# Selective-scan mixer, routed experts and causal attention layers over eight samples

A Trainium2 kernel in raw Bass, and a series of changes to it. Each change is traced through the code, then its result is given.

The kernel runs `B` = 8 laps, one sample per lap, with a front part (convolution and a 16-state selective scan) and a back part (a first routed expert stage, causal attention, and a second expert stage). PE does the matmuls into eight PSUM banks, ACT the table functions, DVE the scans and elementwise work, Pool some products and copies, and SP the DMAs. Each `Signal` is a semaphore that its producer raises a fixed number of times per lap, after a head start of one full lap, so that a wait on lap `b - 1` passes in lap 0. `wait(eng, sig, b, k)` blocks an engine until the k-th increment of lap `b`. Reuse of a buffer across engines is ordered by such counts.

## The inputs

The reference program's inputs, by name, type and shape:

~~~text
L0_attn_input_tensor: float32 [8, 512, 128]
L0_attn_in_proj_w: float32 [512, 128]
L0_attn_conv_w: float32 [256, 4]
L0_attn_conv_b: float32 [256]
L0_attn_x_proj_w: float32 [40, 256]
L0_attn_dt_proj_w: float32 [256, 8]
L0_attn_dt_proj_b: float32 [256]
L0_attn_A_log: float32 [256, 16]
L0_attn_D_skip: float32 [256]
L0_attn_out_proj_w: float32 [128, 256]
L0_attn_ln0_g: float32 [128]
L0_attn_ln0_b: float32 [128]
L0_attn_q_w: float32 [128, 128]
L0_attn_q_b: float32 [128]
L0_attn_k_w: float32 [128, 128]
L0_attn_k_b: float32 [128]
L0_attn_w_g: float32 [128, 1]
L0_attn_proj_w: float32 [128, 128]
L0_attn_proj_b: float32 [128]
L0_attn_fl_w: float32 [128, 128]
L0_attn_fl_b: float32 [128]
L0_attn_lni_g: float32 [128]
L0_attn_lni_b: float32 [128]
L0_attn_ln1_g: float32 [128]
L0_attn_ln1_b: float32 [128]
L0_attn_d1_w: float32 [512, 128]
L0_attn_d1_b: float32 [512]
L0_attn_d2_w: float32 [128, 512]
L0_attn_d2_b: float32 [128]
L0_attn_ln2_g: float32 [128]
L0_attn_ln2_b: float32 [128]
L0_ffn_W1: float32 [8, 128, 512]
L0_ffn_b1: float32 [8, 512]
L0_ffn_W2: float32 [8, 512, 128]
L0_ffn_b2: float32 [8, 128]
L0_ffn_Wr: float32 [128, 8]
L0_ffn_br: float32 [8]
L0_ffn_gamma: float32 [128]
L0_ffn_beta: float32 [128]
L1_attn_wq: float32 [1024, 128]
L1_attn_bq: float32 [1024]
L1_attn_wk: float32 [1024, 128]
L1_attn_bk: float32 [1024]
L1_attn_wv: float32 [1024, 128]
L1_attn_bv: float32 [1024]
L1_attn_wo: float32 [128, 1024]
L1_attn_bo: float32 [128]
L1_ffn_Wg: float32 [128, 8]
L1_ffn_bg: float32 [8]
L1_ffn_W1: float32 [8, 128, 512]
L1_ffn_W2: float32 [8, 512, 128]
L1_ffn_W3: float32 [8, 128, 512]
~~~

## The kernel

This version passes the check below. Parts that the changes do not touch are left out, as marked.

~~~python
from contextlib import ExitStack
import numpy as np
import concourse.bass as bass
from concourse import mybir
ALU = mybir.AluOpType
ACT = mybir.ActivationFunctionType
AX = mybir.AxisListType
F32 = mybir.dt.float32
BF16 = mybir.dt.bfloat16
U32 = mybir.dt.uint32
B, S, D = 8, 512, 128
P = 128
TILES = S // P
INNER = 2 * D
HALVES = INNER // P
STATES = 16
RANK = D // 16
TAPS = 4
PAD = TAPS - 1
HEADS, DK = 16, 64
PAIRS = HEADS // 2
EXPERTS = 8
HID = 4 * D
CHUNKS = HID // P
PICKS = 2
EXPERT_COLS = HID + CHUNKS * D + CHUNKS + 1
TINY = 1e-24
LIFT = float(2 ** 20)
MASKED = -1e30
VECS = {}
# ... lines 31 to 36 left out
N_VECS = sum(n for _, n in VECS.values())
WEIGHTS = {}
# ... lines 39 to 44 left out
N_WEIGHTS = sum(n for _, n in WEIGHTS.values())
class Signal:
    def __init__(self, ctx, nc, name, per, unit=1):
        self.sem, self.per, self.unit = ctx.enter_context(nc.semaphore(name)), per, unit
    def at(self, b, k=None):
        k = self.per if k is None else k
        return b * (self.per * self.unit) + (self.per + k) * self.unit
    def head_start(self, engine):
        engine.sem_inc(self.sem, self.per * self.unit)
class Norm:
    def __init__(self, ctx, nc, name, x, ready, mean, var, eps, centred, square, rstd):
        self.name, self.x, self.ready, self.mean, self.var, self.eps = name, x, ready, mean, var, eps
        self.centred, self.square, self.rstd = centred, square, rstd
# ... lines 58 to 62 left out
def build(nc, xT, weights, vecs, conv_rows, dt_w, a_log, moe_up, moe_gate, moe_down, experts,
          row_biases, cos, sin, identity, causal, row_of, in_u_w, outT):
    ctx = ExitStack()
    with ctx:
        def sb(name, shape, dt=F32):
            return ctx.enter_context(nc.sbuf_tensor(name, shape, dt))
        def signal(name, per=1, unit=1):
            return Signal(ctx, nc, name, per, unit)
        W = sb("W", [P, N_WEIGHTS])
        V_ = sb("V_", [P, N_VECS])
        def w(name, lo=0, n=P):
            at = WEIGHTS[name][0] + lo
            return W[:, at:at + n]
        def vec(name, k=0):
            at = VECS[name][0] + k
            return V_[:, at:at + 1]
# ... lines 79 to 96 left out
        X = sb("X", [P, S])
        XN = sb("XN", [P, PAD + S])
        xn = XN[:, PAD:PAD + S]
        US = sb("US", [P, HALVES, S])
        SR = sb("SR", [P, HALVES, S])
        DELTA = sb("DELTA", [P, HALVES, S])
        DU = sb("DU", [P, HALVES, S])
        DA = sb("DA", [P, 2, HALVES, S])
        D1 = sb("D1", [P, HALVES, S])
        HS = sb("HS", [P, HALVES, S])
        HC = sb("HC", [P, 2, HALVES, S])
        Y = sb("Y", [P, HALVES, S])
        S3 = sb("S3", [96, S], BF16)
        S3B = HC[0:96, 0, 0, :].bitcast(BF16)[:, 0:S]
        DT = HC[0:RANK, 0, 1, :]
# ... lines 112 to 115 left out
        XNB = sb("XNB", [P, S])
        X2 = sb("X2", [P, S])
        XN2 = sb("XN2", [P, S])
        EW = sb("EW", [P, PICKS, EXPERT_COLS])
        REG = sb("REG", [P, 20, S])
        def reg(k):
            return REG[:, k, :]
        CX, CSQ, CR, H, QP, KP, Q, RK, LNI = (reg(k) for k in range(9))
# ... lines 124 to 127 left out
        V = REG[:, 0:8, :].rearrange("p (t h) s -> p t (h s)", t=TILES)
        ROT, ROT2 = reg(8), reg(9)
        QK = REG[:, 10:14, :].rearrange("p (r a) s -> p r a s", r=2)
        PR = REG[:, 14:16, :]
        PT = REG[:, 16:18, :]
        O, OT = reg(18), reg(19)
        XS = REG[:, 8:10, :]
        SL = REG[:, 10:12, :]
        HH = REG[:, 12:15, :]
        small = sb("small", [P, 64])
        gate_s = reg(16)[:, 0:TILES * 64].rearrange("p (t c) -> p t c", t=TILES)
        gate_i = sb("gate_i", [P, TILES, 8], U32)
        pick_i = sb("pick_i", [1, 8], U32)
        maxes = sb("maxes", [P, 2, 8])
        rows = sb("rows", [P, 2, 8])
        FB, FC, FM = (ctx.enter_context(nc.psum_tensor(n, [P, S], F32)) for n in ("FB", "FC", "FM"))
        G = [ctx.enter_context(nc.psum_tensor(f"G{k}", [P, S], F32)) for k in range(5)]
        N_CONST = 15
        n_loads = 16 * N_CONST
        dve_passed, pool_passed, sp_passed = (ctx.enter_context(nc.semaphore(f"{e}_passed")) for e in ("dve", "pool", "sp"))
        s_const = ctx.enter_context(nc.semaphore("const_loaded"))
        s_made = ctx.enter_context(nc.semaphore("const_made"))
        s_alog = ctx.enter_context(nc.semaphore("alog_exp"))
        s_made_pool = ctx.enter_context(nc.semaphore("const_made_pool"))
        x_in = signal("x_in", 1, 16)
        xb_in = signal("xb_in", 1, 16)
        ew_in = [signal(f"ew_in{k}", 1, 16) for k in range(PICKS)]
        out_st = signal("out_st", 1, 16)
        xn_done = signal("xn_done")
        u_mm = signal("u_mm", 2)
        r_mm = signal("r_mm", 2)
        u_silu = signal("u_silu", 2)
        r_silu = signal("r_silu", 2)
        dt_mm, bc_mm = signal("dt_mm"), signal("bc_mm")
        dt_copy = signal("dt_copy")
        bc_split = signal("bc_split", 6)
        dp_mm = signal("dp_mm", 2)
        soft = signal("soft", 4)
        relu_d = signal("relu_d", 2)
        delta_d = signal("delta_d")
        wide_d = signal("wide_d", 3)
        du_d = signal("du_d")
        skip_y = signal("skip_y", 2)
        b_mm, c_mm = signal("b_mm", STATES), signal("c_mm", STATES)
        da_exp = signal("da_exp", 2 * STATES)
# ... lines 173 to 180 left out
        h_d = signal("h_d", 2)
        q_mm, k_mm = signal("q_mm"), signal("k_mm")
        qp_d, qsq_d, kp_d, ksq_d = signal("qp_d"), signal("qsq_d"), signal("kp_d"), signal("ksq_d")
        qss_mm, kss_mm = signal("qss_mm"), signal("kss_mm")
        qk_cl = signal("qk_cl", 2)
        qk_rs = signal("qk_rs", 4)
        qn_d = signal("qn_d")
        q_gelu = signal("q_gelu")
        qw_mm = signal("qw_mm")
        gu_d = signal("gu_d", 3)
        g_act = signal("g_act", 3)
        gk_d = signal("gk_d")
        proj_mm = signal("proj_mm")
        lni_d = signal("lni_d", 2)
        hsm_d = signal("hsm_d")
        fl_mm = signal("fl_mm")
        m1_d = signal("m1_d")
        h2_d = signal("h2_d", 2)
        d1_mm, d1_gelu = signal("d1_mm", CHUNKS), signal("d1_gelu", CHUNKS)
# ... lines 200 to 243 left out
        n0 = Norm(ctx, nc, "norm_0", M0[:, :], lambda b: (m0_d, b, 1), G[0], G[1], eps12, CX, CSQ, CR)
        ni = Norm(ctx, nc, "norm_i", H, lambda b: (h_d, b, 2), G[2], G[3], eps12, CX, CSQ, CR2)
        n_1 = Norm(ctx, nc, "norm_1", M1, lambda b: (m1_d, b, 1), G[2], G[3], eps12, CX, CSQ, CR)
        n_2 = Norm(ctx, nc, "norm_2", M2, lambda b: (m2_d, b, 1), G[0], G[1], eps12, CX, CSQ, CR)
        nf = Norm(ctx, nc, "norm_f", YF, lambda b: (yf_d, b, 5), G[0], G[1], eps5, CX, CSQ, CR)
        nx = Norm(ctx, nc, "norm_x2", X2[:, :], lambda b: (x2_d, b, 1), G[0], G[1], eps5, CX, CSQ, CR)
        norms = (n1, n0, ni, n_1, n_2, nf, nx)
        def wait(eng, sig, b, k=None):
            eng.wait_ge(sig.sem, sig.at(b, k))
        def wait_apart(eng, passed, sig, b, k=None):
            wait(eng, sig, b, k)
            eng.sem_inc(passed, 1)
        by_pe = [u_mm, r_mm, dt_mm, bc_mm, dp_mm, b_mm, c_mm, m_mm, q_mm, k_mm, qss_mm, kss_mm, qw_mm, proj_mm, fl_mm,
                 d1_mm, d2_mm, lg_mm, wb_mm, e1_mm, e2_mm, v_mm, pj_mm, sc_mm, pt_mm, pv_mm, ot_mm, wo_mm, gl_mm,
                 wt_mm, ug_mm, dn_mm] + [s for n in norms for s in (n.s_mean, n.s_var)]
        by_act = [u_silu, r_silu, soft, da_exp, qp_d, qsq_d, kp_d, ksq_d, qk_rs, q_gelu, g_act, d1_gelu, rt_act,
                  e1_gelu, v_copy, p_exp, pt_copy, ot_copy, gt_act, sl_act] + [s for n in norms for s in (n.s_square, n.s_rstd)]
        by_dve = [xn_done, dt_copy, bc_split, relu_d, delta_d, wide_d, db_mul, scan_d, hc_mul, m0_d, h_d, qk_cl, qn_d, gu_d,
                  gk_d, lni_d, hsm_d, m1_d, h2_d, m2_d, l0a_d, xm_d, rt_d, wb_d, yf_d, l0f_d, x2_d, xn2_d, rot_d,
                  mx_d, nm_d, rec_d, o_d, x3_d, gt_d, xs_d, hh_d, out_d] + [n.s_centred for n in norms]
        by_pool = [du_d, skip_y, y_add, y_gate, xnb_d, rope_d]
        by_sp = [x_in, xb_in, *ew_in, out_st, idx_rd]
        block = ctx.enter_context(nc.Block())
        def laps(eng, front, back, lap):
            front(0)
            with eng.Fori(0, B - 1) as b:
                lap(b)
            back(B - 1)
        @block.sync
        def _(sp):
            for s in by_sp:
                s.head_start(sp)
            for dst, src in ((W[:, :], weights), (V_[:, :], vecs), (dt_lhs[:, :], dt_w), (a_neg[:, :, :], a_log),
# ... lines 277 to 279 left out
                             (cos_t[:, :], cos), (sin_t[:, :], sin), (up_w[:, :, :], moe_up),
                             (gate_w[:, :, :], moe_gate), (down_w[:, :, :, :], moe_down)):
                sp.dma_start(dst, src).then_inc(s_const, 16)
            def load_x(b):
                wait(sp, n1.s_centred, b - 1)
                sp.dma_start(X[:, :], xT[b]).then_inc(x_in.sem, 16)
            def back(b):
                wait(sp, out_d, b - 1)
                sp.dma_start(XB, xT[b]).then_inc(xb_in.sem, 16)
                for k in range(PICKS):
                    wait_apart(sp, sp_passed, e2_mm, b - 1, k + 1)
                    wait(sp, e1_gelu, b - 1, CHUNKS * (k + 1))
                    wait_apart(sp, sp_passed, rt_d, b, 7)
                    e = sp.value_load(pick_i[0:1, k:k + 1], min_val=0, max_val=EXPERTS - 1)
                    sp.dma_start(EW[:, k, :], experts[bass.ds(e, 1), :, :].rearrange("a p c -> (a p) c")).then_inc(ew_in[k].sem, 16)
                sp.sem_inc(idx_rd.sem, 1)
                wait(sp, out_d, b)
                sp.dma_start(outT[b], TMP).then_inc(out_st.sem, 16)
            load_x(0)
            with sp.Fori(0, B - 1) as b:
                load_x(b + 1)
                back(b)
            back(B - 1)
            wait(sp, out_st, B - 1)
        @block.tensor
        def _(pe):
            for s in by_pe:
                s.head_start(pe)
            pe.wait_ge(s_const, n_loads)
            pe.wait_ge(s_made, 15)
            pe.wait_ge(s_made_pool, 1)
            def mean(n, b):
                sig, at, k = n.ready(b)
                wait(pe, sig, at, k)
                pe.matmul(n.mean[:, :], avg[:, :], n.x, start=True, stop=True).then_inc(n.s_mean.sem, 1)
            def var(n, b):
                wait(pe, n.s_square, b)
                pe.matmul(n.var[:, :], avg[:, :], n.square, start=True, stop=True).then_inc(n.s_var.sem, 1)
            def front_start(b):
                wait(pe, m0_d, b - 1)
                mean(n1, b)
                var(n1, b)
                wait(pe, xn_done, b)
                wait(pe, hc_mul, b - 1)
                for h, bank in ((0, FB), (1, FC)):
                    for tap in range(TAPS):
                        mm = pe.matmul(bank[:, :], conv_w[:, tap, h * P:(h + 1) * P], XN[:, tap:tap + S],
                                       start=tap == 0, stop=tap == TAPS - 1)
                    mm.then_inc(u_mm.sem, 1)
                wait(pe, n1.s_rstd, b)
                for h in range(HALVES):
                    if h:
                        wait(pe, r_silu, b, h)
                    pe.matmul(FM[:, :], w("in_res", h * P), xn, start=True, stop=True).then_inc(r_mm.sem, 1)
                wait(pe, u_silu, b)
                for h in range(HALVES):
                    mm = pe.matmul(FB[0:96, :], w("x_bc", h * 96, 96), US[:, h, :], start=h == 0, stop=h == 1)
                mm.then_inc(bc_mm.sem, 1)
                wait(pe, r_silu, b)
                for h in range(HALVES):
                    mm = pe.matmul(FM[0:RANK, :], w("x_dt", h * RANK, RANK), US[:, h, :], start=h == 0, stop=h == 1)
                mm.then_inc(dt_mm.sem, 1)
                wait(pe, dt_copy, b)
                pe.matmul(FC[:, :], dt_lhs[:, 0:P], DT, start=True, stop=True).then_inc(dp_mm.sem, 1)
                pe.matmul(FM[:, :], dt_lhs[:, P:INNER], DT, start=True, stop=True).then_inc(dp_mm.sem, 1)
                wait(pe, bc_split, b)
                wait(pe, soft, b, 2)
                wait(pe, relu_d, b)
            def front_step(b, n):
                if n:
                    wait(pe, db_mul, b, n)
                pe.matmul(FB[:, :], pick[:, n, :], S3[:, :], start=True, stop=True).then_inc(b_mm.sem, 1)
                if n:
                    wait(pe, hc_mul, b, n)
                pe.matmul(FC[:, :], pick[:, STATES + n, :], S3[:, :], start=True, stop=True).then_inc(c_mm.sem, 1)
            def front_end(b):
# ... lines 356 to 359 left out
            def back_start(b):
                wait(pe, out_d, b - 1)
                mean(n0, b)
                var(n0, b)
                wait(pe, xm_d, b)
                pe.matmul(G[4][0:1, 0:EXPERTS], small[:, 0:1], w("router", 0, EXPERTS), start=True, stop=True).then_inc(lg_mm.sem, 1)
                wait(pe, h_d, b)
                pe.matmul(G[0][:, :], w("q"), H, start=True, stop=True).then_inc(q_mm.sem, 1)
                pe.matmul(G[1][:, :], w("k"), H, start=True, stop=True).then_inc(k_mm.sem, 1)
                mean(ni, b)
                wait(pe, rt_d, b, 10)
                pe.matmul(G[4][:, 16:18], ones[0:1, :], small[0:1, 40:42], start=True, stop=True).then_inc(wb_mm.sem, 1)
                wait(pe, qsq_d, b)
                pe.matmul(G[3][:, :], ones[:, :], TMP, start=True, stop=True).then_inc(qss_mm.sem, 1)
                wait(pe, qk_cl, b, 1)
                wait(pe, ksq_d, b)
                pe.matmul(G[3][:, :], ones[:, :], M1, start=True, stop=True).then_inc(kss_mm.sem, 1)
                wait(pe, qk_cl, b, 2)
                var(ni, b)
                wait(pe, q_gelu, b)
# ... lines 380 to 396 left out
            def back_experts(b):
                wait(pe, n_2.s_rstd, b)
                for k in range(PICKS):
# ... lines 400 to 406 left out
                    for c in range(CHUNKS):
                        wait(pe, e1_gelu, b, k * CHUNKS + c + 1)
                        mm = pe.matmul(G[4][:, :], EW[:, k, HID + c * D:HID + (c + 1) * D], F1[:, c, :],
                                       start=c == 0, stop=c == CHUNKS - 1)
                    mm.then_inc(e2_mm.sem, 1)
                mean(nf, b)
                var(nf, b)
# ... lines 414 to 423 left out
            def back_pair(b, j):
                for a, name in enumerate(("wq", "wk")):
                    n = 4 * j + 2 * a
                    if a == 0:
                        if j == 0:
                            wait(pe, v_copy, b)
                        else:
                            wait(pe, p_exp, b, 8 * j)
                    else:
                        wait(pe, rot_d, b, n)
                    pe.matmul(G[0][:, :], w(name, j * P), XN2[:, :], start=True, stop=True).then_inc(pj_mm.sem, 1)
                    pe.matmul(G[1][:, :], w(name + "_swap", j * P), XN2[:, :], start=True, stop=True).then_inc(pj_mm.sem, 1)
                wait(pe, rot_d, b, 4 * j + 4)
                wait(pe, rope_d, b, 2 * j + 2)
                def score(i):
                    n, t, lo = 8 * j + i, i % TILES, (i // TILES) * DK
                    width = (t + 1) * P
                    if i >= 2:
                        wait(pe, p_exp, b, n - 1)
                    pe.matmul(G[i % 2][:, 0:width], QK[lo:lo + DK, j % 2, 0, t * P:(t + 1) * P],
                              QK[lo:lo + DK, j % 2, 1, 0:width], start=True, stop=False)
                    pe.matmul(G[i % 2][:, t * P:width], ident_bf[:, :], causal_bf[:, :], start=False, stop=True).then_inc(sc_mm.sem, 1)
                def turn(i):
                    n, t = 8 * j + i, i % TILES
                    wait(pe, p_exp, b, n + 1)
                    if n:
                        wait(pe, pt_copy, b, n)
                    if j and i == 0:
                        wait(pe, ot_copy, b, j)
                    for c in range(t + 1):
                        mm = pe.transpose(G[2][:, c * P:(c + 1) * P], PR[:, n % 2, c * P:(c + 1) * P], ident[:, :])
                    mm.then_inc(pt_mm.sem, 1)
                def values(i):
                    n, t, h = 8 * j + i, i % TILES, i // TILES
                    wait(pe, pt_copy, b, n + 1)
                    if i == 0 and j:
                        wait(pe, o_d, b, j)
                    col = t * P + h * DK
                    for c in range(t + 1):
                        mm = pe.matmul(G[3][:, col:col + DK], PT[:, n % 2, c * P:(c + 1) * P],
                                       V[:, c, j * P + h * DK:j * P + (h + 1) * DK], start=c == 0, stop=c == t)
                    mm.then_inc(pv_mm.sem, 1)
                n_sc = 2 * TILES
                score(0)
                score(1)
                for i in range(n_sc):
                    turn(i)
                    if i + 2 < n_sc:
                        score(i + 2)
                    values(i)
                wait(pe, o_d, b, j + 1)
                wait(pe, pt_copy, b, 8 * j + 8)
                for t in range(TILES):
                    mm = pe.transpose(G[2][:, t * P:(t + 1) * P], O[:, t * P:(t + 1) * P], ident[:, :])
                mm.then_inc(ot_mm.sem, 1)
                wait(pe, ot_copy, b, j + 1)
                pe.matmul(G[4][:, :], w("wo", j * D), OT, start=j == 0, stop=j == PAIRS - 1,
                          skip_group_check=True).then_inc(wo_mm.sem, 1)
            def back_gate(b):
# ... lines 483 to 485 left out
                wait(pe, x3_d, b)
                wait(pe, gt_d, b)
            def back_expert(b, e):
                first = 5 * e
                def ring(k):
                    return 2 * (k % 2)
# ... lines 492 to 517 left out
            def front(b):
                front_start(b)
                for n in range(STATES):
                    front_step(b, n)
                front_end(b)
# ... lines 523 to 542 left out
        def _(act):
            for s in by_act:
                s.head_start(act)
            act.wait_ge(s_const, n_loads)
            act.activation(a_neg[:, :, :], a_neg[:, :, :], ACT.Exp).then_inc(s_alog, 1)
            act.wait_ge(s_made, 15)
            def square(n, b):
                wait(act, n.s_centred, b)
                act.activation(n.square, n.centred, ACT.Square).then_inc(n.s_square.sem, 1)
# ... lines 552 to 556 left out
            def front_start(b):
                wait(act, y_add, b - 1)
                square(n1, b)
                rstd(n1, b)
                wait(act, y_gate, b - 1)
                for h, bank in ((0, FB), (1, FC)):
                    wait(act, u_mm, b, h + 1)
                    act.activation(US[:, h, :], bank[:, :], ACT.Silu, bias=vec("conv_b", h)).then_inc(u_silu.sem, 1)
                for h in range(HALVES):
                    wait(act, r_mm, b, h + 1)
                    act.activation(SR[:, h, :], FM[:, :], ACT.Silu).then_inc(r_silu.sem, 1)
                wait(act, scan_d, b - 1)
                for h, bank in ((0, FC), (1, FM)):
                    wait(act, dp_mm, b, h + 1)
                    act.activation(D1[:, h, :], bank[:, :], ACT.Abs, bias=vec("dt_b", h)).then_inc(soft.sem, 1)
                wait(act, soft, b, 2)
                act.activation(D1[:, :, :], D1[:, :, :], ACT.Exp, scale=-1.0).then_inc(soft.sem, 1)
                wait(act, wide_d, b, 2)
                act.activation(DELTA[:, :, :], DELTA[:, :, :], ACT.Ln).then_inc(soft.sem, 1)
                wait(act, delta_d, b)
            def front_step(b, n):
                if n >= 2:
                    wait(act, scan_d, b, n - 1)
                for h in range(HALVES):
                    act.activation(DA[:, n % 2, h, 1:S], DELTA[:, h, 1:S], ACT.Exp,
                                   scale=a_neg[:, h, n:n + 1]).then_inc(da_exp.sem, 1)
            def front_end(b):
                pass
            def back_start(b):
# ... lines 586 to 593 left out
                act.activation(M1, G[1][:, :], ACT.Square, bias=vec("k_b")).then_inc(ksq_d.sem, 1)
                wait(act, rt_d, b, 3)
                act.activation(small[0:1, 16:24], small[0:1, 8:16], ACT.Exp, bias=small[0:1, 5:6], accum_out=small[0:1, 6:7]).then_inc(rt_act.sem, 1)
                wait(act, rt_d, b, 8)
                act.activation(small[0:1, 38:40], small[0:1, 24:26], ACT.Exp, bias=small[0:1, 7:8], accum_out=small[0:1, 36:37]).then_inc(rt_act.sem, 1)
                for k, buf in ((0, CR), (1, RK)):
                    wait(act, qk_cl, b, k + 1)
                    act.activation(buf, buf, ACT.Ln, scale=LIFT).then_inc(qk_rs.sem, 1)
                    wait(act, qk_rs, b, 2 * k + 1)
                    act.activation(buf, buf, ACT.Exp, scale=-0.5, bias=lift_back[:, 0:1]).then_inc(qk_rs.sem, 1)
                square(ni, b)
                rstd(ni, b)
                wait(act, qn_d, b)
                act.activation(Q, CR, ACT.Gelu).then_inc(q_gelu.sem, 1)
                wait(act, gu_d, b, 1)
                act.activation(GK, G[4][:, :], ACT.Square, accum_out=small[:, 43:44]).then_inc(g_act.sem, 1)
                wait(act, gu_d, b, 2)
                act.activation(small[:, 45:46], small[:, 44:45], ACT.Ln, scale=LIFT).then_inc(g_act.sem, 1)
                wait(act, g_act, b, 2)
# ... lines 613 to 620 left out
            def back_experts(b):
                for k in range(PICKS):
                    for c in range(CHUNKS):
# ... lines 624 to 626 left out
                        elif c == 0:
                            wait(act, e2_mm, b, 1)
                        at = HID + CHUNKS * D + c
                        act.activation(F1[:, c, :], G[c][:, :], ACT.Gelu, bias=EW[:, k, at:at + 1]).then_inc(e1_gelu.sem, 1)
# ... lines 631 to 639 left out
            def back_pair(b, j):
                def weights_of(i):
                    n, t = 8 * j + i, i % TILES
                    width = (t + 1) * P
                    wait(act, nm_d, b, n + 1)
                    if n >= 2:
                        wait(act, pt_mm, b, n - 1)
                    act.activation(PR[:, n % 2, 0:width], G[i % 2][:, 0:width], ACT.Exp, scale=DK ** -0.5,
                                   bias=maxes[:, 1, i:i + 1], accum_out=rows[:, 0, i:i + 1]).then_inc(p_exp.sem, 1)
                def copy_turned(i):
                    n, t = 8 * j + i, i % TILES
                    width = (t + 1) * P
                    wait(act, pt_mm, b, n + 1)
                    if n >= 2:
                        wait(act, pv_mm, b, n - 1)
                    act.activation(PT[:, n % 2, 0:width], G[2][:, 0:width], ACT.Copy).then_inc(pt_copy.sem, 1)
                n_sc = 2 * TILES
                if j:
                    wait(act, rec_d, b, j)
                weights_of(0)
                for i in range(n_sc):
                    if i + 1 < n_sc:
                        weights_of(i + 1)
                    copy_turned(i)
                wait(act, ot_mm, b, j + 1)
                if j:
                    wait(act, wo_mm, b, j)
                act.activation(OT, G[2][:, :], ACT.Identity, bias=vec("bv", j)).then_inc(ot_copy.sem, 1)
            def back_gate(b):
                wait(act, gt_d, b, 7)
                act.activation(gate_s[:, :, 26:27], gate_s[:, :, 25:26], ACT.Exp).then_inc(gt_act.sem, 1)
            def back_expert(b, e):
# ... lines 672 to 678 left out
            def front(b):
                front_start(b)
                for n in range(STATES):
                    front_step(b, n)
                front_end(b)
# ... lines 684 to 700 left out
        def _(dve):
            for s in by_dve:
                s.head_start(dve)
            dve.wait_ge(s_const, n_loads)
            made = (lambda ins: ins.then_inc(s_made, 1))
            made(dve.memset(avg[:, :], 1.0 / P))
# ... lines 707 to 720 left out
            def centre(n, b):
                wait(dve, n.s_mean, b)
                dve.tensor_tensor(n.centred, n.x, n.mean[:, :], ALU.subtract).then_inc(n.s_centred.sem, 1)
# ... lines 724 to 728 left out
            def front_start(b):
                wait(dve, y_add, b - 1)
                centre(n1, b)
                wait(dve, n1.s_rstd, b)
                wait(dve, xnb_d, b - 1)
                dve.tensor_tensor(xn, n1.centred, n1.rstd, ALU.mult).then_inc(xn_done.sem, 1)
                wait(dve, c_mm, b - 1)
                wait(dve, bc_mm, b)
                dve.tensor_copy(S3[:, :], FB[0:96, :]).then_inc(bc_split.sem, 1)
                wait(dve, bc_split, b, 1)
                dve.tensor_tensor(R1, FB[0:96, :], S3[:, :], ALU.subtract).then_inc(bc_split.sem, 1)
                wait(dve, dt_mm, b)
                dve.tensor_copy(DT, FM[0:RANK, :]).then_inc(dt_copy.sem, 1)
                wait(dve, bc_split, b, 2)
                dve.tensor_copy(S3B, R1).then_inc(bc_split.sem, 1)
                wait(dve, bc_split, b, 3)
                dve.tensor_tensor(R1[64:96, :], R1[64:96, :], S3B[64:96, :], ALU.subtract).then_inc(bc_split.sem, 1)
                dve.tensor_copy(S3[32:64, :], S3B[32:64, :]).then_inc(bc_split.sem, 1)
                wait(dve, bc_split, b, 5)
                dve.tensor_copy(S3[64:96, :], R1[64:96, :]).then_inc(bc_split.sem, 1)
                for h, bank in ((0, FC), (1, FM)):
                    wait(dve, soft, b, h + 1)
                    dve.tensor_scalar(HS[:, h, :], bank[:, :], vec("dt_b", h), 0.0, ALU.add, ALU.max).then_inc(relu_d.sem, 1)
                wait(dve, soft, b, 3)
                dve.tensor_scalar(DELTA[:, :, :], D1[:, :, :], 1.0, None, ALU.add).then_inc(wide_d.sem, 1)
                wait(dve, wide_d, b, 1)
                dve.scalar_tensor_tensor(D1[:, :, :], DELTA[:, :, :], -1.0, D1[:, :, :], ALU.add, ALU.subtract).then_inc(wide_d.sem, 1)
                wait(dve, wide_d, b, 2)
                wait(dve, relu_d, b)
                dve.tensor_tensor(HS[:, :, :], HS[:, :, :], D1[:, :, :], ALU.subtract).then_inc(wide_d.sem, 1)
                wait(dve, soft, b, 4)
                wait(dve, wide_d, b, 3)
                dve.tensor_tensor(DELTA[:, :, :], HS[:, :, :], DELTA[:, :, :], ALU.add).then_inc(delta_d.sem, 1)
            def front_step(b, n):
                wait(dve, b_mm, b, n + 1)
                if n == 0:
                    wait(dve, du_d, b)
                    wait(dve, delta_d, b)
                dve.tensor_tensor(D1[:, :, :], DU[:, :, :], FB[:, :].unsqueeze(1).to_broadcast([P, HALVES, S]), ALU.mult).then_inc(db_mul.sem, 1)
                wait(dve, db_mul, b, n + 1)
                wait(dve, da_exp, b, 2 * n + 2)
                dve.tensor_tensor_scan(HS[:, :, :].rearrange("p h s -> p (h s)"), DA[:, n % 2, :, :].rearrange("p h s -> p (h s)"),
                                       D1[:, :, :].rearrange("p h s -> p (h s)"), 0.0, ALU.mult, ALU.add).then_inc(scan_d.sem, 1)
                wait(dve, scan_d, b, n + 1)
                wait(dve, c_mm, b, n + 1)
                if n >= 2:
                    wait(dve, y_add, b, n - 1)
                dve.tensor_tensor(HC[:, n % 2, :, :], HS[:, :, :], FC[:, :].unsqueeze(1).to_broadcast([P, HALVES, S]), ALU.mult).then_inc(hc_mul.sem, 1)
            def front_end(b):
                wait(dve, m_mm, b)
                dve.tensor_tensor(M0[:, :], xn, FM[:, :], ALU.add).then_inc(m0_d.sem, 1)
            def back_start(b):
                wait(dve, out_st, b - 1)
                centre(n0, b)
                wait(dve, xnb_d, b)
                dve.tensor_reduce(small[:, 1:2], XNB[:, :], AX.X, ALU.add).then_inc(xm_d.sem, 1)
                wait(dve, xm_d, b, 1)
                dve.tensor_scalar(small[:, 0:1], small[:, 1:2], 1.0 / S, None, ALU.mult).then_inc(xm_d.sem, 1)
                affine(n0, b, H, vec("ln0_g"), vec("ln0_b"), h_d)
                step = [0]
                def chain(ins):
                    step[0] += 1
                    ins.then_inc(rt_d.sem, 1)
                    wait_apart(dve, dve_passed, rt_d, b, step[0])
                wait(dve, lg_mm, b)
                chain(dve.tensor_tensor(small[0:1, 8:16], G[4][0:1, 0:8], row_bias[0:1, 0:8], ALU.add))
                chain(dve.tensor_reduce(small[0:1, 4:5], small[0:1, 8:16], AX.X, ALU.max))
                chain(dve.tensor_scalar(small[0:1, 5:6], small[0:1, 4:5], -1.0, None, ALU.mult))
                wait(dve, rt_act, b, 1)
                chain(dve.reciprocal(small[0:1, 3:4], small[0:1, 6:7]))
                chain(dve.tensor_scalar(small[0:1, 48:56], small[0:1, 16:24], small[0:1, 3:4], None, ALU.mult))
                wait_apart(dve, dve_passed, idx_rd, b - 1)
                chain(dve.max(small[0:1, 24:32], small[0:1, 48:56]))
                chain(dve.max_index(pick_i[0:1, :], small[0:1, 24:32], small[0:1, 48:56]))
                chain(dve.tensor_scalar(small[0:1, 7:8], small[0:1, 24:25], -1.0, None, ALU.mult))
                wait(dve, rt_act, b, 2)
                chain(dve.reciprocal(small[0:1, 37:38], small[0:1, 36:37]))
                chain(dve.tensor_scalar(small[0:1, 40:42], small[0:1, 38:40], small[0:1, 37:38], None, ALU.mult))
                wait(dve, wb_mm, b)
                dve.tensor_copy(small[:, 32:34], G[4][:, 16:18]).then_inc(wb_d.sem, 1)
                wait(dve, qss_mm, b)
                dve.tensor_scalar(CR, G[3][:, :], TINY, None, ALU.max).then_inc(qk_cl.sem, 1)
                wait(dve, kss_mm, b)
                dve.tensor_scalar(RK, G[3][:, :], TINY, None, ALU.max).then_inc(qk_cl.sem, 1)
                centre(ni, b)
                wait(dve, qk_rs, b, 2)
                wait(dve, qp_d, b)
                dve.tensor_tensor(CR, CR, QP, ALU.mult).then_inc(qn_d.sem, 1)
                affine(ni, b, LNI, vec("lni_g"), vec("lni_b"), lni_d)
                wait(dve, qw_mm, b)
                dve.tensor_tensor_reduce(out=YF, in0=Q, in1=G[4][:, :], scale=1.0, scalar=0.0, op0=ALU.mult, op1=ALU.add,
                                         accum_out=small[:, 42:43]).then_inc(gu_d.sem, 1)
                wait(dve, g_act, b, 1)
                dve.tensor_scalar(small[:, 44:45], small[:, 43:44], 1.0 / D, TINY, ALU.mult, ALU.max).then_inc(gu_d.sem, 1)
                wait(dve, g_act, b, 3)
                wait(dve, gu_d, b, 1)
                dve.tensor_scalar(small[:, 47:48], small[:, 42:43], float(D) ** -0.5, small[:, 46:47], ALU.mult, ALU.mult).then_inc(gu_d.sem, 1)
                wait(dve, gu_d, b, 3)
                wait(dve, kp_d, b)
                wait(dve, qk_rs, b, 4)
                dve.scalar_tensor_tensor(GK, KP, small[:, 47:48], RK, ALU.mult, ALU.mult).then_inc(gk_d.sem, 1)
                wait(dve, proj_mm, b)
                wait(dve, lni_d, b)
                dve.scalar_tensor_tensor(TMP, G[0][:, :], vec("proj_b"), LNI, ALU.add, ALU.mult).then_inc(hsm_d.sem, 1)
                wait(dve, fl_mm, b)
                dve.scalar_tensor_tensor(M1, G[1][:, :], vec("fl_b"), H, ALU.add, ALU.add).then_inc(m1_d.sem, 1)
                centre(n_1, b)
                affine(n_1, b, H2, vec("ln1_g"), vec("ln1_b"), h2_d)
                wait(dve, d2_mm, b)
                dve.scalar_tensor_tensor(M2, G[4][:, :], vec("d2_b"), H2, ALU.add, ALU.add).then_inc(m2_d.sem, 1)
# ... lines 839 to 843 left out
            def back_experts(b):
# ... lines 845 to 854 left out
                for k, wk in ((0, w0), (1, w1)):
                    wait(dve, e2_mm, b, k + 1)
                    wait(dve, yf_d, b, 3 + k)
                    dve.scalar_tensor_tensor(YF, G[4][:, :], wk, YF, ALU.mult, ALU.add).then_inc(yf_d.sem, 1)
# ... lines 859 to 865 left out
            def back_values(b):
                pass
            def back_pair(b, j):
                for a, name in enumerate(("bq", "bk")):
                    n = 4 * j + 2 * a
                    if n:
                        wait(dve, rope_d, b, n // 2)
                    wait(dve, pj_mm, b, n + 1)
                    dve.scalar_tensor_tensor(ROT, G[0][:, :], vec(name, j), cos_t[:, :], ALU.add, ALU.mult).then_inc(rot_d.sem, 1)
                    wait(dve, pj_mm, b, n + 2)
                    dve.scalar_tensor_tensor(ROT2, G[1][:, :], vec(name + "_swap", j), sin_t[:, :], ALU.add, ALU.mult).then_inc(rot_d.sem, 1)
                if j:
                    wait(dve, p_exp, b, 8 * j)
                for i in range(2 * TILES):
                    n, width = 8 * j + i, (i % TILES + 1) * P
                    wait(dve, sc_mm, b, n + 1)
                    dve.tensor_reduce(maxes[:, 0, i:i + 1], G[i % 2][:, 0:width], AX.X, ALU.max).then_inc(mx_d.sem, 1)
                    wait(dve, mx_d, b, n + 1)
                    dve.tensor_scalar(maxes[:, 1, i:i + 1], maxes[:, 0, i:i + 1], -DK ** -0.5, None, ALU.mult).then_inc(nm_d.sem, 1)
                wait(dve, p_exp, b, 8 * j + 8)
                dve.reciprocal(rows[:, 1, :], rows[:, 0, :]).then_inc(rec_d.sem, 1)
                wait(dve, rec_d, b, j + 1)
                wait(dve, pv_mm, b, 8 * j + 8)
                if j:
                    wait(dve, ot_mm, b, j)
                dve.tensor_tensor(O.rearrange("p (t h d) -> p t h d", t=TILES, h=2),
                                  G[3][:, :].rearrange("p (t h d) -> p t h d", t=TILES, h=2),
                                  rows[:, 1, :].rearrange("p (h t) -> p t h", h=2).unsqueeze(3).to_broadcast([P, TILES, 2, DK]),
                                  ALU.mult).then_inc(o_d.sem, 1)
            def back_gate(b):
                step = [0]
                def chain(ins):
                    step[0] += 1
                    ins.then_inc(gt_d.sem, 1)
                    wait_apart(dve, dve_passed, gt_d, b, step[0])
                gs = gate_s
                wait(dve, gl_mm, b)
                chain(dve.tensor_tensor(gs[:, :, 0:8], G[3][:, 0:32].rearrange("p (t e) -> p t e", e=8),
                                        row_bias[:, 8:16].unsqueeze(1).to_broadcast([P, TILES, 8]), ALU.add))
                for t in range(TILES):
                    dve.max(gs[:, t, 8:16], gs[:, t, 0:8]).then_inc(gt_d.sem, 1)
                step[0] += TILES
                wait_apart(dve, dve_passed, gt_d, b, step[0])
                for t in range(TILES):
                    ins = dve.max_index(gate_i[:, t, :], gs[:, t, 8:16], gs[:, t, 0:8])
                chain(ins)
                chain(dve.tensor_tensor(gs[:, :, 25:26], gs[:, :, 9:10], gs[:, :, 8:9], ALU.subtract))
                chain(dve.tensor_copy(gs[:, :, 16:24], gate_i[:, :, :]))
                wait(dve, gt_act, b)
                chain(dve.tensor_scalar(gs[:, :, 24:25], gs[:, :, 26:27], 1.0, None, ALU.add))
                chain(dve.reciprocal(gs[:, :, 27:28], gs[:, :, 24:25]))
                chain(dve.tensor_tensor(gs[:, :, 28:29], gs[:, :, 27:28], gs[:, :, 26:27], ALU.mult))
# ... lines 918 to 941 left out
            def back_end(b):
                wait(dve, dn_mm, b)
                wait(dve, x3_d, b)
                dve.tensor_tensor(TMP, X2[:, :], G[4][:, :], ALU.add).then_inc(out_d.sem, 1)
            def front(b):
                front_start(b)
                for n in range(STATES):
                    front_step(b, n)
                front_end(b)
# ... lines 951 to 967 left out
                    front_end(f)
            laps(dve, front, lap, lambda b: lap(b, b + 1))
        @block.gpsimd
        def _(pool):
            for s in by_pool:
                s.head_start(pool)
            pool.wait_ge(s_const, n_loads)
            pool.tensor_tensor(conv_w[:, TAPS - 1, :], conv_w[:, TAPS - 1, :], in_u, ALU.mult).then_inc(s_made_pool, 1)
            def front_start(b):
                wait_apart(pool, pool_passed, u_silu, b)
                for h in range(HALVES):
                    pool.tensor_scalar(Y[:, h, :], US[:, h, :], vec("D_skip", h), None, ALU.mult).then_inc(skip_y.sem, 1)
                wait(pool, delta_d, b)
                wait(pool, db_mul, b - 1)
                pool.tensor_tensor(DU[:, :, :], DELTA[:, :, :], US[:, :, :], ALU.mult).then_inc(du_d.sem, 1)
            def front_step(b, n):
                wait(pool, hc_mul, b, n + 1)
                if n == 0:
                    wait(pool, skip_y, b)
                else:
                    wait(pool, y_add, b, n)
                pool.tensor_tensor(Y[:, :, :], Y[:, :, :], HC[:, n % 2, :, :], ALU.add).then_inc(y_add.sem, 1)
            def front_end(b):
                wait(pool, y_add, b)
                wait(pool, r_silu, b)
                pool.tensor_tensor(Y[:, :, :], Y[:, :, :], SR[:, :, :], ALU.mult).then_inc(y_gate.sem, 1)
                wait(pool, yf_d, b - 1)
                wait_apart(pool, pool_passed, m0_d, b)
                pool.tensor_copy(XNB[:, :], xn).then_inc(xnb_d.sem, 1)
            def back_pair(b, j):
                for a in range(2):
                    n = 2 * j + a
                    wait(pool, rot_d, b, 2 * n + 2)
                    if j >= 2:
                        wait(pool, sc_mm, b, 8 * (j - 1))
                    pool.tensor_tensor(QK[:, j % 2, a, :], ROT, ROT2, ALU.add).then_inc(rope_d.sem, 1)
            def front(b):
                front_start(b)
                for n in range(STATES):
                    front_step(b, n)
                front_end(b)
# ... lines 1009 to 1020 left out
def lay_out(inputs):
    L0, L1 = "L0_attn_", "L1_attn_"
    g = {k: np.asarray(v) for k, v in inputs.items()}
    def stack_rows(t):
        n = t.shape[0] // P
        return t.reshape(n, P, -1).transpose(1, 0, 2).reshape(P, -1)
# ... lines 1027 to 1054 left out
    cos = np.tile(np.cos(angle), (2, 1)).astype(np.float32)
    sin = np.tile(np.sin(angle) * sign, (2, 1)).astype(np.float32)
# ... lines 1057 to 1068 left out
def program(shapes):
    import concourse.bacc as bacc
    nc = bacc.Bacc("TRN2", target_bir_lowering=False, num_devices=1)
    args = [nc.dram_tensor(k, s, F32, kind="ExternalInput").ap() for k, s in shapes.items()]
    out = nc.dram_tensor("outT", (B, D, S), F32, kind="ExternalOutput").ap()
# ... lines 1074 to 1082 left out
~~~

## The check

Each version is built for the chip and then run in the instruction-level simulator with its race detector on. The run must end, and the outputs must be finite and agree with the reference within bounds. A version can fail by a data race (a PSUM bank conflict among them), a semaphore race, a deadlock, NaN or inf, wrong values, a read of memory that it has not written, or a refusal by the build. The simulator fills memory that was never written with NaN and refuses most reads of bytes that still belong to an earlier tile.

## Change 1, to the kernel above

This one passes the check and is taken as given; a later change starts from it.

~~~diff
--- before.py
+++ after.py
@@ -897,7 +897,7 @@
                 def chain(ins):
                     step[0] += 1
                     ins.then_inc(gt_d.sem, 1)
-                    wait_apart(dve, dve_passed, gt_d, b, step[0])
+                    wait(dve, gt_d, b, step[0])
                 gs = gate_s
                 wait(dve, gl_mm, b)
                 chain(dve.tensor_tensor(gs[:, :, 0:8], G[3][:, 0:32].rearrange("p (t e) -> p t e", e=8),
@@ -905,7 +905,7 @@
                 for t in range(TILES):
                     dve.max(gs[:, t, 8:16], gs[:, t, 0:8]).then_inc(gt_d.sem, 1)
                 step[0] += TILES
-                wait_apart(dve, dve_passed, gt_d, b, step[0])
+                wait(dve, gt_d, b, step[0])
                 for t in range(TILES):
                     ins = dve.max_index(gate_i[:, t, :], gs[:, t, 8:16], gs[:, t, 0:8])
                 chain(ins)
~~~

## Change 2, on top of change 1

~~~diff
--- before.py
+++ after.py
@@ -142,9 +142,6 @@
         rows = sb("rows", [P, 2, 8])
         FB, FC, FM = (ctx.enter_context(nc.psum_tensor(n, [P, S], F32)) for n in ("FB", "FC", "FM"))
         G = [ctx.enter_context(nc.psum_tensor(f"G{k}", [P, S], F32)) for k in range(5)]
-        N_CONST = 15
-        n_loads = 16 * N_CONST
-        dve_passed, pool_passed, sp_passed = (ctx.enter_context(nc.semaphore(f"{e}_passed")) for e in ("dve", "pool", "sp"))
         s_const = ctx.enter_context(nc.semaphore("const_loaded"))
         s_made = ctx.enter_context(nc.semaphore("const_made"))
         s_alog = ctx.enter_context(nc.semaphore("alog_exp"))
@@ -160,7 +157,7 @@
         r_silu = signal("r_silu", 2)
         dt_mm, bc_mm = signal("dt_mm"), signal("bc_mm")
         dt_copy = signal("dt_copy")
-        bc_split = signal("bc_split", 6)
+        bc_split = signal("bc_split", 7)
         dp_mm = signal("dp_mm", 2)
         soft = signal("soft", 4)
         relu_d = signal("relu_d", 2)
@@ -187,7 +184,7 @@
         qn_d = signal("qn_d")
         q_gelu = signal("q_gelu")
         qw_mm = signal("qw_mm")
-        gu_d = signal("gu_d", 3)
+        gu_d = signal("gu_d", 4)
         g_act = signal("g_act", 3)
         gk_d = signal("gk_d")
         proj_mm = signal("proj_mm")
@@ -250,19 +247,18 @@
         norms = (n1, n0, ni, n_1, n_2, nf, nx)
         def wait(eng, sig, b, k=None):
             eng.wait_ge(sig.sem, sig.at(b, k))
-        def wait_apart(eng, passed, sig, b, k=None):
-            wait(eng, sig, b, k)
-            eng.sem_inc(passed, 1)
         by_pe = [u_mm, r_mm, dt_mm, bc_mm, dp_mm, b_mm, c_mm, m_mm, q_mm, k_mm, qss_mm, kss_mm, qw_mm, proj_mm, fl_mm,
                  d1_mm, d2_mm, lg_mm, wb_mm, e1_mm, e2_mm, v_mm, pj_mm, sc_mm, pt_mm, pv_mm, ot_mm, wo_mm, gl_mm,
                  wt_mm, ug_mm, dn_mm] + [s for n in norms for s in (n.s_mean, n.s_var)]
         by_act = [u_silu, r_silu, soft, da_exp, qp_d, qsq_d, kp_d, ksq_d, qk_rs, q_gelu, g_act, d1_gelu, rt_act,
                   e1_gelu, v_copy, p_exp, pt_copy, ot_copy, gt_act, sl_act] + [s for n in norms for s in (n.s_square, n.s_rstd)]
-        by_dve = [xn_done, dt_copy, bc_split, relu_d, delta_d, wide_d, db_mul, scan_d, hc_mul, m0_d, h_d, qk_cl, qn_d, gu_d,
+        by_dve = [xn_done, dt_copy, bc_split, relu_d, delta_d, db_mul, scan_d, hc_mul, m0_d, h_d, qk_cl, qn_d, gu_d,
                   gk_d, lni_d, hsm_d, m1_d, h2_d, m2_d, l0a_d, xm_d, rt_d, wb_d, yf_d, l0f_d, x2_d, xn2_d, rot_d,
                   mx_d, nm_d, rec_d, o_d, x3_d, gt_d, xs_d, hh_d, out_d] + [n.s_centred for n in norms]
         by_pool = [du_d, skip_y, y_add, y_gate, xnb_d, rope_d]
         by_sp = [x_in, xb_in, *ew_in, out_st, idx_rd]
+        N_CONST = 15
+        n_loads = 16 * N_CONST
         block = ctx.enter_context(nc.Block())
         def laps(eng, front, back, lap):
             front(0)
@@ -286,11 +282,11 @@
             def back(b):
                 wait(sp, out_d, b - 1)
                 sp.dma_start(XB, xT[b]).then_inc(xb_in.sem, 16)
+                wait(sp, rt_d, b, 7)
                 for k in range(PICKS):
-                    wait_apart(sp, sp_passed, e2_mm, b - 1, k + 1)
+                    e = sp.value_load(pick_i[0:1, k:k + 1], min_val=0, max_val=EXPERTS - 1)
+                    wait(sp, e2_mm, b - 1, k + 1)
                     wait(sp, e1_gelu, b - 1, CHUNKS * (k + 1))
-                    wait_apart(sp, sp_passed, rt_d, b, 7)
-                    e = sp.value_load(pick_i[0:1, k:k + 1], min_val=0, max_val=EXPERTS - 1)
                     sp.dma_start(EW[:, k, :], experts[bass.ds(e, 1), :, :].rearrange("a p c -> (a p) c")).then_inc(ew_in[k].sem, 16)
                 sp.sem_inc(idx_rd.sem, 1)
                 wait(sp, out_d, b)
@@ -746,6 +742,8 @@
                 dve.tensor_copy(S3[32:64, :], S3B[32:64, :]).then_inc(bc_split.sem, 1)
                 wait(dve, bc_split, b, 5)
                 dve.tensor_copy(S3[64:96, :], R1[64:96, :]).then_inc(bc_split.sem, 1)
+                wait(dve, bc_split, b, 6)
+                dve.engine_nop().then_inc(bc_split.sem, 1)
                 for h, bank in ((0, FC), (1, FM)):
                     wait(dve, soft, b, h + 1)
                     dve.tensor_scalar(HS[:, h, :], bank[:, :], vec("dt_b", h), 0.0, ALU.add, ALU.max).then_inc(relu_d.sem, 1)
@@ -789,7 +787,7 @@
                 def chain(ins):
                     step[0] += 1
                     ins.then_inc(rt_d.sem, 1)
-                    wait_apart(dve, dve_passed, rt_d, b, step[0])
+                    wait(dve, rt_d, b, step[0])
                 wait(dve, lg_mm, b)
                 chain(dve.tensor_tensor(small[0:1, 8:16], G[4][0:1, 0:8], row_bias[0:1, 0:8], ALU.add))
                 chain(dve.tensor_reduce(small[0:1, 4:5], small[0:1, 8:16], AX.X, ALU.max))
@@ -797,7 +795,7 @@
                 wait(dve, rt_act, b, 1)
                 chain(dve.reciprocal(small[0:1, 3:4], small[0:1, 6:7]))
                 chain(dve.tensor_scalar(small[0:1, 48:56], small[0:1, 16:24], small[0:1, 3:4], None, ALU.mult))
-                wait_apart(dve, dve_passed, idx_rd, b - 1)
+                wait(dve, idx_rd, b - 1)
                 chain(dve.max(small[0:1, 24:32], small[0:1, 48:56]))
                 chain(dve.max_index(pick_i[0:1, :], small[0:1, 24:32], small[0:1, 48:56]))
                 chain(dve.tensor_scalar(small[0:1, 7:8], small[0:1, 24:25], -1.0, None, ALU.mult))
@@ -826,6 +824,7 @@
                 wait(dve, gu_d, b, 3)
                 wait(dve, kp_d, b)
                 wait(dve, qk_rs, b, 4)
+                dve.engine_nop().then_inc(gu_d.sem, 1)
                 dve.scalar_tensor_tensor(GK, KP, small[:, 47:48], RK, ALU.mult, ALU.mult).then_inc(gk_d.sem, 1)
                 wait(dve, proj_mm, b)
                 wait(dve, lni_d, b)
@@ -974,7 +973,7 @@
             pool.wait_ge(s_const, n_loads)
             pool.tensor_tensor(conv_w[:, TAPS - 1, :], conv_w[:, TAPS - 1, :], in_u, ALU.mult).then_inc(s_made_pool, 1)
             def front_start(b):
-                wait_apart(pool, pool_passed, u_silu, b)
+                wait(pool, u_silu, b)
                 for h in range(HALVES):
                     pool.tensor_scalar(Y[:, h, :], US[:, h, :], vec("D_skip", h), None, ALU.mult).then_inc(skip_y.sem, 1)
                 wait(pool, delta_d, b)
@@ -992,7 +991,7 @@
                 wait(pool, r_silu, b)
                 pool.tensor_tensor(Y[:, :, :], Y[:, :, :], SR[:, :, :], ALU.mult).then_inc(y_gate.sem, 1)
                 wait(pool, yf_d, b - 1)
-                wait_apart(pool, pool_passed, m0_d, b)
+                wait(pool, m0_d, b)
                 pool.tensor_copy(XNB[:, :], xn).then_inc(xnb_d.sem, 1)
             def back_pair(b, j):
                 for a in range(2):
~~~

The change removes `wait_apart`, hoists SP's `rt_d` wait and `value_load`, adds an `engine_nop` counted on each of `bc_split` and `gu_d`, and takes `wide_d` out of `by_dve`. Two things are to be checked: whether `wide_d` reaches the counts that its waits in `front_start` name, and whether the increments of `bc_split` and `gu_d` in each lap match their new sizes.

`wide_d` is `signal("wide_d", 3)`, so `at(0, 1)` is 3 + 1 = 4 and `at(0, 2)` is 5. The 3 is the head start, which DVE gives only to members of `by_dve`, and `wide_d` is no longer in that list. In lap 0 the `tensor_scalar` into `DELTA` raises it from 0 to 1, and DVE then meets `wait(dve, wide_d, b, 1)`, which needs 4. The other two increments are DVE instructions behind that wait, so DVE waits on itself.

The other engines stop in turn. ACT needs 5 at `wait(act, wide_d, b, 2)`. Pool waits for `delta_d`. PE has the `soft` count of 2 that it asks for and both `relu_d` counts, so it issues step 0's two matmuls and parks for n = 1 at `wait(pe, db_mul, b, n)`. SP parks at `wait(sp, rt_d, b, 7)`. DVE owes all of these.

`bc_split` gets six counted instructions plus the `engine_nop`, seven in all, and `gu_d` gets three plus one, four in all. Both match their sizes. The kernel deadlocks in lap 0 on `wide_d`.

Verdict: it deadlocks.

Result: the version deadlocked.

~~~text
DeadlockException: Deadlock detected!
simulate(): machine quiescent with 53 timeline(s) still parked — deadlock:
  core 0 I-102: parked on SemWait { wait: SyncWait { sync_type: semaphore, id: 166, ant_name: Some("rt_d"), wait_mode: sem_ge_reg, wait_value: None, wait_reg: Some("SP_tmp_98") }, receive_overhead_ns: 0 }
  core 0 I-276: parked on DeviceAcquire { device: Engine { engine: PE, component: WAIT_STAGE }, role: OTHER, parts: DeviceParts { mask: 65535, mode: 0 } }
  core 0 I-276: parked on SemWait { wait: SyncWait { sync_type: semaphore, id: 128, ant_name: Some("db_mul"), wait_mode: sem_ge_imm, wait_value: Some(17), wait_reg: None }, receive_overhead_ns: 29 }
  core 0 I-278: parked on DeviceAcquire { device: Engine { engine: PE, component: WAIT_STAGE }, role: OTHER, parts: DeviceParts { mask: 65535, mode: 0 } }
[cut]
~~~

## Change 3, to the kernel above

This one passes the check and is taken as given; a later change starts from it.

~~~diff
--- before.py
+++ after.py
@@ -974,7 +974,7 @@
             pool.wait_ge(s_const, n_loads)
             pool.tensor_tensor(conv_w[:, TAPS - 1, :], conv_w[:, TAPS - 1, :], in_u, ALU.mult).then_inc(s_made_pool, 1)
             def front_start(b):
-                wait_apart(pool, pool_passed, u_silu, b)
+                wait(pool, u_silu, b)
                 for h in range(HALVES):
                     pool.tensor_scalar(Y[:, h, :], US[:, h, :], vec("D_skip", h), None, ALU.mult).then_inc(skip_y.sem, 1)
                 wait(pool, delta_d, b)
@@ -992,7 +992,7 @@
                 wait(pool, r_silu, b)
                 pool.tensor_tensor(Y[:, :, :], Y[:, :, :], SR[:, :, :], ALU.mult).then_inc(y_gate.sem, 1)
                 wait(pool, yf_d, b - 1)
-                wait_apart(pool, pool_passed, m0_d, b)
+                wait(pool, m0_d, b)
                 pool.tensor_copy(XNB[:, :], xn).then_inc(xnb_d.sem, 1)
             def back_pair(b, j):
                 for a in range(2):
~~~

## Change 4, to the kernel above

~~~diff
--- before.py
+++ after.py
@@ -263,6 +263,8 @@
                   mx_d, nm_d, rec_d, o_d, x3_d, gt_d, xs_d, hh_d, out_d] + [n.s_centred for n in norms]
         by_pool = [du_d, skip_y, y_add, y_gate, xnb_d, rope_d]
         by_sp = [x_in, xb_in, *ew_in, out_st, idx_rd]
+        N_CONST = 15
+        n_loads = 16 * N_CONST
         block = ctx.enter_context(nc.Block())
         def laps(eng, front, back, lap):
             front(0)
@@ -286,11 +288,11 @@
             def back(b):
                 wait(sp, out_d, b - 1)
                 sp.dma_start(XB, xT[b]).then_inc(xb_in.sem, 16)
+                wait(sp, rt_d, b, 7)
                 for k in range(PICKS):
-                    wait_apart(sp, sp_passed, e2_mm, b - 1, k + 1)
+                    e = sp.value_load(pick_i[0:1, k:k + 1], min_val=0, max_val=EXPERTS - 1)
+                    wait(sp, e2_mm, b - 1, k + 1)
                     wait(sp, e1_gelu, b - 1, CHUNKS * (k + 1))
-                    wait_apart(sp, sp_passed, rt_d, b, 7)
-                    e = sp.value_load(pick_i[0:1, k:k + 1], min_val=0, max_val=EXPERTS - 1)
                     sp.dma_start(EW[:, k, :], experts[bass.ds(e, 1), :, :].rearrange("a p c -> (a p) c")).then_inc(ew_in[k].sem, 16)
                 sp.sem_inc(idx_rd.sem, 1)
                 wait(sp, out_d, b)
~~~

The change gives SP's `back` one plain `rt_d` wait before the loop, puts each `value_load` ahead of the `e2_mm` and `e1_gelu` waits, and repeats the definitions of `N_CONST` and `n_loads`. Two things are to be checked: whether both `value_load` calls read `pick_i` after this lap's `max_index` and before the next, and whether `EW[:, k, :]` is rewritten only after its last readers.

`max_index` into `pick_i` is step 7 of the `rt_d` chain, and DVE waits for each step before the next. SP's single `wait(sp, rt_d, b, 7)` stands before the loop. The count never falls, so one wait covers both `value_load` calls. `sp.sem_inc(idx_rd.sem, 1)` comes after both copies, and each copy needs the `e` of its load. DVE waits for `idx_rd` of `b - 1` before step 6 of the next chain, so both loads read this lap's picks.

The copy into `EW[:, k, :]` still follows `wait(sp, e2_mm, b - 1, k + 1)` and `wait(sp, e1_gelu, b - 1, CHUNKS * (k + 1))`. The first count comes from the last matmul of pick k. By the Trainium skill's page "TensorE: Matmul & The Clock Gate", matmuls complete in program order, so PE's earlier reads of that slot are over too. The second count, 4 or 8, covers the four `Gelu` calls that read their bias from `EW[:, k, at:at + 1]`. The unchanged `wait(sp, out_d, b - 1)` at the top of `back` puts the copy after DVE's last step of that lap, so any read of the slot by DVE in `back_experts` is over as well. The repeated `N_CONST` and `n_loads` assign 15 and 240 again.

Verdict: it passes the check.

Result: the version passed the check.

## Change 5, on top of change 3

~~~diff
--- before.py
+++ after.py
@@ -142,9 +142,6 @@
         rows = sb("rows", [P, 2, 8])
         FB, FC, FM = (ctx.enter_context(nc.psum_tensor(n, [P, S], F32)) for n in ("FB", "FC", "FM"))
         G = [ctx.enter_context(nc.psum_tensor(f"G{k}", [P, S], F32)) for k in range(5)]
-        N_CONST = 15
-        n_loads = 16 * N_CONST
-        dve_passed, pool_passed, sp_passed = (ctx.enter_context(nc.semaphore(f"{e}_passed")) for e in ("dve", "pool", "sp"))
         s_const = ctx.enter_context(nc.semaphore("const_loaded"))
         s_made = ctx.enter_context(nc.semaphore("const_made"))
         s_alog = ctx.enter_context(nc.semaphore("alog_exp"))
@@ -160,7 +157,7 @@
         r_silu = signal("r_silu", 2)
         dt_mm, bc_mm = signal("dt_mm"), signal("bc_mm")
         dt_copy = signal("dt_copy")
-        bc_split = signal("bc_split", 6)
+        bc_split = signal("bc_split", 7)
         dp_mm = signal("dp_mm", 2)
         soft = signal("soft", 4)
         relu_d = signal("relu_d", 2)
@@ -187,7 +184,7 @@
         qn_d = signal("qn_d")
         q_gelu = signal("q_gelu")
         qw_mm = signal("qw_mm")
-        gu_d = signal("gu_d", 3)
+        gu_d = signal("gu_d", 4)
         g_act = signal("g_act", 3)
         gk_d = signal("gk_d")
         proj_mm = signal("proj_mm")
@@ -250,9 +247,6 @@
         norms = (n1, n0, ni, n_1, n_2, nf, nx)
         def wait(eng, sig, b, k=None):
             eng.wait_ge(sig.sem, sig.at(b, k))
-        def wait_apart(eng, passed, sig, b, k=None):
-            wait(eng, sig, b, k)
-            eng.sem_inc(passed, 1)
         by_pe = [u_mm, r_mm, dt_mm, bc_mm, dp_mm, b_mm, c_mm, m_mm, q_mm, k_mm, qss_mm, kss_mm, qw_mm, proj_mm, fl_mm,
                  d1_mm, d2_mm, lg_mm, wb_mm, e1_mm, e2_mm, v_mm, pj_mm, sc_mm, pt_mm, pv_mm, ot_mm, wo_mm, gl_mm,
                  wt_mm, ug_mm, dn_mm] + [s for n in norms for s in (n.s_mean, n.s_var)]
@@ -263,6 +257,8 @@
                   mx_d, nm_d, rec_d, o_d, x3_d, gt_d, xs_d, hh_d, out_d] + [n.s_centred for n in norms]
         by_pool = [du_d, skip_y, y_add, y_gate, xnb_d, rope_d]
         by_sp = [x_in, xb_in, *ew_in, out_st, idx_rd]
+        N_CONST = 15
+        n_loads = 16 * N_CONST
         block = ctx.enter_context(nc.Block())
         def laps(eng, front, back, lap):
             front(0)
@@ -286,11 +282,11 @@
             def back(b):
                 wait(sp, out_d, b - 1)
                 sp.dma_start(XB, xT[b]).then_inc(xb_in.sem, 16)
+                wait(sp, rt_d, b, 13)
                 for k in range(PICKS):
-                    wait_apart(sp, sp_passed, e2_mm, b - 1, k + 1)
+                    e = sp.value_load(pick_i[0:1, k:k + 1], min_val=0, max_val=EXPERTS - 1)
+                    wait(sp, e2_mm, b - 1, k + 1)
                     wait(sp, e1_gelu, b - 1, CHUNKS * (k + 1))
-                    wait_apart(sp, sp_passed, rt_d, b, 7)
-                    e = sp.value_load(pick_i[0:1, k:k + 1], min_val=0, max_val=EXPERTS - 1)
                     sp.dma_start(EW[:, k, :], experts[bass.ds(e, 1), :, :].rearrange("a p c -> (a p) c")).then_inc(ew_in[k].sem, 16)
                 sp.sem_inc(idx_rd.sem, 1)
                 wait(sp, out_d, b)
@@ -367,7 +363,7 @@
                 pe.matmul(G[0][:, :], w("q"), H, start=True, stop=True).then_inc(q_mm.sem, 1)
                 pe.matmul(G[1][:, :], w("k"), H, start=True, stop=True).then_inc(k_mm.sem, 1)
                 mean(ni, b)
-                wait(pe, rt_d, b, 10)
+                wait(pe, rt_d, b, 12)
                 pe.matmul(G[4][:, 16:18], ones[0:1, :], small[0:1, 40:42], start=True, stop=True).then_inc(wb_mm.sem, 1)
                 wait(pe, qsq_d, b)
                 pe.matmul(G[3][:, :], ones[:, :], TMP, start=True, stop=True).then_inc(qss_mm.sem, 1)
@@ -746,6 +742,8 @@
                 dve.tensor_copy(S3[32:64, :], S3B[32:64, :]).then_inc(bc_split.sem, 1)
                 wait(dve, bc_split, b, 5)
                 dve.tensor_copy(S3[64:96, :], R1[64:96, :]).then_inc(bc_split.sem, 1)
+                wait(dve, bc_split, b, 6)
+                dve.engine_nop().then_inc(bc_split.sem, 1)
                 for h, bank in ((0, FC), (1, FM)):
                     wait(dve, soft, b, h + 1)
                     dve.tensor_scalar(HS[:, h, :], bank[:, :], vec("dt_b", h), 0.0, ALU.add, ALU.max).then_inc(relu_d.sem, 1)
@@ -789,7 +787,7 @@
                 def chain(ins):
                     step[0] += 1
                     ins.then_inc(rt_d.sem, 1)
-                    wait_apart(dve, dve_passed, rt_d, b, step[0])
+                    wait(dve, rt_d, b, step[0])
                 wait(dve, lg_mm, b)
                 chain(dve.tensor_tensor(small[0:1, 8:16], G[4][0:1, 0:8], row_bias[0:1, 0:8], ALU.add))
                 chain(dve.tensor_reduce(small[0:1, 4:5], small[0:1, 8:16], AX.X, ALU.max))
@@ -797,7 +795,7 @@
                 wait(dve, rt_act, b, 1)
                 chain(dve.reciprocal(small[0:1, 3:4], small[0:1, 6:7]))
                 chain(dve.tensor_scalar(small[0:1, 48:56], small[0:1, 16:24], small[0:1, 3:4], None, ALU.mult))
-                wait_apart(dve, dve_passed, idx_rd, b - 1)
+                wait(dve, idx_rd, b - 1)
                 chain(dve.max(small[0:1, 24:32], small[0:1, 48:56]))
                 chain(dve.max_index(pick_i[0:1, :], small[0:1, 24:32], small[0:1, 48:56]))
                 chain(dve.tensor_scalar(small[0:1, 7:8], small[0:1, 24:25], -1.0, None, ALU.mult))
@@ -826,6 +824,7 @@
                 wait(dve, gu_d, b, 3)
                 wait(dve, kp_d, b)
                 wait(dve, qk_rs, b, 4)
+                dve.engine_nop().then_inc(gu_d.sem, 1)
                 dve.scalar_tensor_tensor(GK, KP, small[:, 47:48], RK, ALU.mult, ALU.mult).then_inc(gk_d.sem, 1)
                 wait(dve, proj_mm, b)
                 wait(dve, lni_d, b)
@@ -897,7 +896,7 @@
                 def chain(ins):
                     step[0] += 1
                     ins.then_inc(gt_d.sem, 1)
-                    wait_apart(dve, dve_passed, gt_d, b, step[0])
+                    wait(dve, gt_d, b, step[0])
                 gs = gate_s
                 wait(dve, gl_mm, b)
                 chain(dve.tensor_tensor(gs[:, :, 0:8], G[3][:, 0:32].rearrange("p (t e) -> p t e", e=8),
@@ -905,7 +904,7 @@
                 for t in range(TILES):
                     dve.max(gs[:, t, 8:16], gs[:, t, 0:8]).then_inc(gt_d.sem, 1)
                 step[0] += TILES
-                wait_apart(dve, dve_passed, gt_d, b, step[0])
+                wait(dve, gt_d, b, step[0])
                 for t in range(TILES):
                     ins = dve.max_index(gate_i[:, t, :], gs[:, t, 8:16], gs[:, t, 0:8])
                 chain(ins)
~~~

The change removes `wait_apart`, hoists SP's `value_load`, raises the `rt_d` counts awaited by SP and PE to 13 and 12, and adds an `engine_nop` counted on each of `bc_split` and `gu_d`. Two things are to be checked: whether `rt_d` can reach those counts without DVE first needing `wb_mm` or `idx_rd`, and whether `bc_split` and `gu_d` rise by their new sizes each lap.

DVE's `chain` in `back_start` has ten steps, and each raises `rt_d` once. After the tenth, DVE meets `wait(dve, wb_mm, b)`. In lap 0, `at(0, 12)` is the head start plus 12, while `rt_d` stands at the head start plus 10. PE waits for that 12 before the matmul that raises `wb_mm`. The eleventh increment of `rt_d` belongs to the next lap's chain, behind DVE's `wb_mm` wait. So DVE waits for PE's matmul, PE waits for two more DVE steps, and neither moves. `idx_rd` plays no part here, because lap 0's wait on `b - 1` is met by the head start.

SP's `wait(sp, rt_d, b, 13)` is a second fault, three beyond the ten. It withholds the `EW` copies, but DVE waits for the `e2_mm` results that use them in `back_experts`, after the `wb_mm` wait, so the circle with PE closes first.

`bc_split` gets six counted instructions plus the `engine_nop`, seven in all, and `gu_d` three plus one. Both match, and the kernel still deadlocks in lap 0.

Verdict: it deadlocks.

Result: the version deadlocked.

~~~text
DeadlockException: Deadlock detected!
simulate(): machine quiescent with 20 timeline(s) still parked — deadlock:
  Core 0: DVE waits for PE, PE waits for DVE.
  The program has branches, so an instruction said to be still to come may never run.
  Core 0: DVE is stuck at I-5076 (TensorCopy, kernel.py:806): wb_mm (Sem168) is 1 and must be >= 2. PE I-368 (Matmult, kernel.py:3
~~~
